# A change to a kernel

A Trainium2 kernel in Tile. Each change is traced through the code before it is run; then its result is given, and at the end why.

## The inputs

From the reference program:

~~~python
kernel_name = 'mk_conv_seq_d2_conv_nchw256_6d8f5b'
~~~

The reference program's inputs, by name, type and shape:

~~~text
x: float32 [4, 256, 64, 64]
L0_conv_wq: float32 [32, 256]
L0_conv_bq: float32 [32]
L0_conv_wk: float32 [32, 256]
L0_conv_bk: float32 [32]
L0_conv_wv: float32 [256, 256]
L0_conv_bv: float32 [256]
L0_conv_gamma: float32 [1]
L1_conv_gn1_w: float32 [256]
L1_conv_gn1_b: float32 [256]
L1_conv_f_w: float32 [96, 256]
L1_conv_f_b: float32 [96]
L1_conv_v_w: float32 [96, 256]
L1_conv_v_b: float32 [96]
L1_conv_proj_w: float32 [256, 96]
L1_conv_proj_b: float32 [256]
L1_conv_sim_alpha: float32 []
L1_conv_sim_beta: float32 []
L1_conv_ls1: float32 [256]
L1_conv_gn2_w: float32 [256]
L1_conv_gn2_b: float32 [256]
L1_conv_mlp_w1: float32 [1024, 256]
L1_conv_mlp_b1: float32 [1024]
L1_conv_mlp_w2: float32 [256, 1024]
L1_conv_mlp_b2: float32 [256]
L1_conv_ls2: float32 [256]
L1_conv_dw_w: float32 [256]
L1_conv_dw_g: float32 [256]
L1_conv_dw_b: float32 [256]
L1_conv_dw_m: float32 [256]
L1_conv_dw_v: float32 [256]
L1_conv_pw_w: float32 [256, 256]
L1_conv_pw_g: float32 [256]
L1_conv_pw_b: float32 [256]
L1_conv_pw_m: float32 [256]
L1_conv_pw_v: float32 [256]
~~~

## The kernel

This version passes the check below. Parts that the changes do not touch are left out, as marked.

~~~python
from contextlib import ExitStack
import concourse.bass as bass
import concourse.tile as tile
from concourse import mybir
from concourse.masks import make_identity
from concourse._compat import with_exitstack
F32 = mybir.dt.float32
AF = mybir.ActivationFunctionType
ALU = mybir.AluOpType
AX = mybir.AxisListType
P = 128
B, C, H, W = 4, 256, 64, 64
N = H * W
KC = C // P
NB = 512
NBLK = N // NB
XT = 1024
D = 32
HEADS, HD = 4, 24
ED = HEADS * HD
HID = 4 * C
GN_EPS = 1e-5
BN_EPS = 1e-3
L2_EPS = 1e-12
RG, GRP = 4, N // NB
LEAD, SLOTS = 9, 10
PC = [
    "gn1_w", "gn1_b", "gn2_w", "gn2_b", "ls1", "proj_b", "ls2", "mlp_b2",
    "dw_w", "dw_g", "dw_b", "dw_m", "dw_v", "pw_g", "pw_b", "pw_m", "pw_v",
]
PV = {"b1": 0, "f_b": 8, "bq": 9, "bk": 10, "alpha": 11, "beta": 12, "gamma": 13}
NPV = 14
K_H4, K_H64, K_BD, K_POOL = 0, 4, 68, 164
NK = 676
@with_exitstack
def attention_then_cluster_block(
    ctx: ExitStack,
    tc: tile.TileContext,
    x: bass.AP,
    wqk: bass.AP,
    wv: bass.AP,
    wfv: bass.AP,
    wproj: bass.AP,
    w1: bass.AP,
    w2: bass.AP,
    wpw: bass.AP,
    pc: bass.AP,
    pv: bass.AP,
    bv: bass.AP,
    v_b: bass.AP,
    consts: bass.AP,
    out: bass.AP,
):
    nc = tc.nc
    PSUM = bass.MemoryType.PSUM
    const = ctx.enter_context(tc.tile_pool(name="const", bufs=1))
    big = ctx.enter_context(tc.tile_pool(name="big", bufs=1))
    spool = ctx.enter_context(tc.tile_pool(name="spool", bufs=N // XT + SLOTS))
    work = ctx.enter_context(tc.tile_pool(name="work", bufs=2))
    small = ctx.enter_context(tc.tile_pool(name="small", bufs=2))
    ps_s = ctx.enter_context(tc.tile_pool(name="ps_s", bufs=2, space=PSUM))
    ps_a = ctx.enter_context(tc.tile_pool(name="ps_a", bufs=1, space=PSUM))
    ps_m = ctx.enter_context(tc.tile_pool(name="ps_m", bufs=2, space=PSUM))
    def load_x(b, t):
        xb = x[b].rearrange("(k p) h w -> p k (h w)", p=P)
        xt = spool.tile([P, KC, XT], F32, tag="s", name=f"x_{b}_{t}")
        for k in range(KC):
            nc.sync.dma_start(out=xt[:, k, :], in_=xb[:, k, t * XT : (t + 1) * XT])
        return xt
    def loaded(name, ap, shape):
        t = const.tile(shape, F32, name=name)
        nc.sync.dma_start(out=t, in_=ap)
        return t
    wqk_s = const.tile([P, KC, 2, D], F32, name="wqk_s")
    for k in range(KC):
        nc.sync.dma_start(out=wqk_s[:, k], in_=wqk[k * P : (k + 1) * P, :, :D])
    pv_s = loaded("pv_s", pv, [P, NPV])
    bqk_s = const.tile([P, 2], F32, name="bqk_s")
    for r in range(RG):
        nc.sync.dma_start(
            out=bqk_s[r * D : (r + 1) * D, :], in_=pv[:D, PV["bq"] : PV["bq"] + 2]
        )
    xs0 = [load_x(0, t) for t in range(2)]
    wv_s = loaded("wv_s", wv.rearrange("(k p) m -> p k m", p=P), [P, KC, C])
    gbv = const.tile([P, KC], F32, name="gbv")
    nc.sync.dma_start(out=gbv, in_=bv.rearrange("(k p) -> p k", p=P))
    xs0 += [load_x(0, t) for t in range(2, N // XT)]
    pc_s = loaded("pc_s", pc.rearrange("(k p) n -> p k n", p=P), [P, KC, len(PC)])
    h64 = loaded("h64", consts[:, K_H64:K_BD], [P, 64])
    pool_w = const.tile([P, 8, 32], F32, name="pool_w")
    nc.gpsimd.memset(pool_w, 0.0)
    nc.sync.dma_start(
        out=pool_w[:, :, :16], in_=consts[:, K_POOL : K_POOL + P].rearrange("p (j s) -> p j s", j=8)
    )
    wfv_l = spool.tile([P, KC, 2 * ED], F32, tag="s", name="wfv_l")
    nc.sync.dma_start(out=wfv_l, in_=wfv.rearrange("(k p) m -> p k m", p=P))
    mix = const.tile([P, KC, 2, 2 * ED + 32], F32, name="mix")
    for f in range(2):
        nc.gpsimd.tensor_copy(mix[:, :, f, 16 : 16 + 2 * ED], wfv_l)
    fvb = const.tile([P, 2 * ED], F32, name="fvb")
    nc.sync.dma_start(out=fvb[:, ED:], in_=v_b.partition_broadcast(P))
    wproj_s = const.tile([ED + 1, C], F32, name="wproj_s")
    nc.sync.dma_start(out=wproj_s[:ED], in_=wproj)
    ipb = PC.index("proj_b")
    nc.sync.dma_start(out=wproj_s[ED:, :], in_=pc[:, ipb : ipb + 1].rearrange("c o -> o c"))
    w1_s = loaded("w1_s", w1.rearrange("(k p) m -> p k m", p=P), [P, KC, HID])
    w2_s = loaded("w2_s", w2.rearrange("(k p) m -> p k m", p=P), [P, HID // P, C])
    wpw_s = loaded("wpw_s", wpw.rearrange("(k p) m -> p k m", p=P), [P, KC, C])
    ident = const.tile([P, P], F32, name="ident")
    make_identity(nc, ident)
    ones = const.tile([P, P], F32, name="ones")
    nc.gpsimd.memset(ones, 1.0)
    avg = const.tile([P, P], F32, name="avg")
    nc.gpsimd.memset(avg, 1.0 / P)
    left = const.tile([P, P], F32, name="left")
    nc.vector.tensor_tensor(left, ident, avg, ALU.subtract)
    rank = const.tile([P, 4], F32, name="rank")
    for m in range(4):
        nc.gpsimd.memset(rank[:, m : m + 1], 4.0 - m)
    def par(name, k=None):
        i = PC.index(name)
        return pc_s[:, :, i] if k is None else pc_s[:, k, i : i + 1]
    def pvc(name, p=P, off=0):
        i = PV[name] + off
        return pv_s[:p, i : i + 1]
    def rsqrt(dst, src, eps, meanwhile=lambda: None):
        nc.vector.tensor_scalar(dst, src, eps, None, ALU.add)
        nc.scalar.activation(dst, dst, AF.Sqrt)
        meanwhile()
        nc.vector.reciprocal(dst, dst)
    dw_d = const.tile([P, KC], F32, name="dw_d")
    dw_e = const.tile([P, KC], F32, name="dw_e")
    pw_s = const.tile([P, KC], F32, name="pw_s")
    pw_e = const.tile([P, KC], F32, name="pw_e")
    lsb1 = const.tile([P, KC], F32, name="lsb1")
    ab = const.tile([P, 2], F32, name="ab")
    fb_w = const.tile([ED, P], F32, name="fb_w")
    wf_t = const.tile([ED, C], F32, name="wf_t")
    W_A, W_CD = w1_s[:, 0, : HID // 2], w1_s[:, 0, HID // 2 :]
    W_B, W_D = w1_s[:, 1, : HID // 2], w1_s[:, 1, HID // 2 :]
    def derived():
        for s, e, g, v, m, b_ in (
            (dw_d, dw_e, "dw_g", "dw_v", "dw_m", "dw_b"),
            (pw_s, pw_e, "pw_g", "pw_v", "pw_m", "pw_b"),
        ):
            rsqrt(s, par(v), BN_EPS)
            nc.vector.tensor_tensor(s, s, par(g), ALU.mult)
            nc.vector.tensor_tensor(e, s, par(m), ALU.mult)
            nc.vector.tensor_tensor(e, par(b_), e, ALU.subtract)
        nc.vector.tensor_tensor(dw_d, dw_d, par("dw_w"), ALU.mult)
        nc.vector.tensor_tensor(lsb1, par("ls2"), par("mlp_b2"), ALU.mult)
        nc.vector.tensor_tensor(lsb1, lsb1, dw_d, ALU.mult)
        nc.vector.tensor_tensor(dw_e, dw_e, lsb1, ALU.add)
        nc.gpsimd.tensor_tensor(W_CD, W_CD, W_D, ALU.add)
        nc.gpsimd.tensor_scalar(W_D, W_D, -1.0, None, ALU.mult)
        nc.vector.tensor_scalar(gbv, gbv, pvc("gamma"), None, ALU.mult)
        nc.vector.tensor_scalar(ab, pv_s[:, PV["alpha"] : PV["alpha"] + 2], 0.5, None, ALU.mult)
        tps = ps_m.tile([P, NB], F32, tag="m", name="wf_p")
        for k in range(KC):
            nc.tensor.transpose(
                tps[:ED, k * P : (k + 1) * P], mix[:, k, 0, 16 : 16 + ED], ident
            )
        nc.tensor.matmul(tps[:, C : C + ED], fb_w, ident[:ED, :ED], start=True, stop=True)
        nc.vector.tensor_copy(wf_t, tps[:ED, :C])
        nc.vector.tensor_copy(fvb[:, :ED], tps[:, C : C + ED])
    gab = const.tile([P, 2 * KC], F32, name="gab")
    probe = const.tile([P, 1], F32, name="probe")
    nc.gpsimd.memset(probe, 1.0)
    def table(f):
        nc.scalar.activation(probe, probe, f)
    def group_norm(b, which, stats, fill, meanwhile=lambda: None):
        nm = f"{which}_{b}"
        mv = small.tile([P, 2], F32, tag="mv", name=f"mv_{nm}")
        nc.vector.bn_aggr(mv, stats.rearrange("p i s -> p (i s)"))
        ps1 = ps_a.tile([P, NB], F32, tag="a0", name=f"gnm_{nm}")
        nc.tensor.matmul(ps1[:, 0:1], left, mv[:, 0:1], start=True, stop=True)
        nc.tensor.matmul(ps1[:, 1:2], avg, mv[:, 0:1], start=True, stop=True)
        fill(1)
        dv = small.tile([P, 2], F32, tag="dv", name=f"dv_{nm}")
        nc.vector.tensor_copy(dv, ps1[:, 0:2])
        nc.vector.scalar_tensor_tensor(
            mv[:, 1:2], dv[:, 0:1], dv[:, 0:1], mv[:, 1:2], ALU.mult, ALU.add
        )
        nc.vector.tensor_scalar(dv[:, 1:2], dv[:, 1:2], -1.0, None, ALU.mult)
        ps2 = ps_a.tile([P, NB], F32, tag="a1", name=f"gnv_{nm}")
        nc.tensor.matmul(ps2[:, 0:1], avg, mv[:, 1:2], start=True, stop=True)
        rstd = small.tile([P, 1], F32, tag="rstd", name=f"rstd_{nm}")
        rsqrt(rstd, ps2[:, 0:1], GN_EPS, meanwhile)
        fill(3 if which == "gn1" else 1)
        if which == "gn2":
            table(AF.Gelu_apprx_tanh)
        ga = small.tile([P, KC], F32, tag="ga", name=f"ga_{nm}")
        gb = small.tile([P, KC], F32, tag="gb", name=f"gb_{nm}")
        nc.vector.tensor_scalar(ga, par(f"{which}_w"), rstd, None, ALU.mult)
        nc.vector.scalar_tensor_tensor(gb, ga, dv[:, 1:2], par(f"{which}_b"), ALU.mult, ALU.add)
        return ga, gb
    def block(tiles, k, nb):
        o = (nb % 2) * NB
        return tiles[nb // 2][:, k, o : o + NB]
    class Parts:
        pass
    def attention(b, xs):
        own = {}
        stats = small.tile([P, 2 * NBLK, 6], F32, tag="stats", name=f"st1_{b}")
        cells = small.tile([P, KC, NBLK, 4], F32, tag="cells", name=f"cells_{b}")
        qs, slots, mxs, accs, tops, rdens, ts = {}, {}, {}, {}, {}, {}, {}
        def k_half(i):
            if i == 0:
                own["k"] = big.tile([P, GRP, P], F32, tag="k", name=f"k_{b}")
            ps = ps_m.tile([P, 2, 2, P], F32, tag="m", name=f"kp_{b}_{i}")
            for t in range(2):
                for k in range(KC):
                    for r in range(RG):
                        nc.tensor.matmul(
                            ps[r * D : (r + 1) * D, t],
                            wqk_s[:, k, 1],
                            xs[2 * i + t][:, k].rearrange("p (g r n) -> p r g n", g=2, r=RG)[:, r],
                            start=(k == 0),
                            stop=(k == KC - 1),
                        )
            nc.scalar.activation(
                own["k"][:, 4 * i : 4 * i + 4, :].rearrange("p (t g) n -> p t g n", t=2),
                ps,
                AF.Identity,
                bias=bqk_s[:, 1:2],
            )
        vps = {}
        def v_half(i):
            if i == 0:
                own["v"] = big.tile([P, N // P, C], F32, tag="v", name=f"v_{b}")
            if i % 2 == 0:
                vps[0] = ps_m.tile([P, 2, C], F32, tag="m", name=f"vp_{b}_{i // 2}")
# ... lines 233 to 241 left out
            if i % 2:
                nc.scalar.copy(own["v"][:, i - 1 : i + 1, :], vps[0])
        def v_pair(i):
            v_half(2 * i)
            v_half(2 * i + 1)
        def q_four(i):
            ps = ps_m.tile([P, NB], F32, tag="m", name=f"qp_{b}_{i}")
            for k in range(KC):
                for r in range(RG):
                    nc.tensor.matmul(
                        ps[r * D : (r + 1) * D],
                        wqk_s[:, k, 0],
                        block(xs, k, 4 * i + r),
                        start=(k == 0),
                        stop=(k == KC - 1),
                    )
            own["q"] = work.tile([P, NB], F32, tag="q4", bufs=1, name=f"q4_{b}_{i}")
            nc.scalar.activation(own["q"], ps, AF.Identity, bias=bqk_s[:, 0:1])
        def q_block(nb, dma=nc.scalar):
            qs[nb] = work.tile([P, NB], F32, tag="q", name=f"q_{b}_{nb}")
            r = nb % 4
            for g in range(RG):
                dma.dma_start(
                    out=qs[nb][g * D : (g + 1) * D], in_=own["q"][r * D : (r + 1) * D]
                )
        def score(u, hooks=None, later=None):
            nb, g = divmod(u, GRP)
            q_s, k_s = qs[nb], own["k"]
            s = slots[u] = spool.tile([P, RG, NB], F32, tag="s", name=f"s_{b}_{u}")
            halves = [
                ps_s.tile([P, 2, NB], F32, tag="s", name=f"sc_{b}_{u}_{h}") for h in range(2)
            ]
            for r in range(RG):
                rows = slice(r * D, (r + 1) * D)
                nc.tensor.matmul(
                    halves[r // 2][:, r % 2, :], k_s[rows, g, :], q_s[rows, :], start=True, stop=True
                )
            if g == 0:
                tops[nb] = work.tile([P, 2, NB], F32, tag="top", bufs=1, name=f"top_{b}_{nb}")
            top = tops[nb]
            if hooks is not None:
                nc.scalar.copy(s[:, 0:2, :], halves[0])
                hooks.append(lambda: nc.scalar.copy(s[:, 2:4, :], halves[1]))
                for h in range(1 if g == 0 else 0, 2):
                    for i in range(2):
                        later.append(
                            lambda h=h, i=i: nc.vector.tensor_tensor(
                                top[:, i], s[:, i] if g == 0 else top[:, i], s[:, 2 * h + i], ALU.max
                            )
                        )
                return
            nc.scalar.copy(s[:, 0:2, :], halves[0])
            if g == 0:
                nc.vector.tensor_tensor(top, halves[1], s[:, 0:2, :], ALU.max)
            else:
                nc.vector.tensor_tensor(top, halves[1], top, ALU.max)
            nc.scalar.copy(s[:, 2:4, :], halves[1])
            if g:
                nc.vector.tensor_tensor(top, halves[0], top, ALU.max)
        def fold(nb):
            top = tops[nb]
            nc.vector.tensor_tensor(top[:, 0], top[:, 0], top[:, 1], ALU.max)
        def across(nb, tag="w2"):
            top = tops.pop(nb)
            tp = ps_m.tile([P, 4, P], F32, tag="m", name=f"tt_{b}_{nb}")
            for j in range(4):
                nc.tensor.transpose(tp[:, j, :], top[:, 0, j * P : (j + 1) * P], ident)
            mx = small.tile([P, 4], F32, tag="mx", name=f"mx_{b}_{nb}")
            nc.vector.tensor_reduce(mx, tp, AX.X, ALU.max)
            dg = work.tile([P, 4, P], F32, tag=tag, bufs=1, name=f"dg_{b}_{nb}")
            nc.vector.tensor_tensor(
                dg,
                ident.unsqueeze(1).to_broadcast([P, 4, P]),
                mx.unsqueeze(2).to_broadcast([P, 4, P]),
                ALU.mult,
            )
            return dg
        def spread(nb, dg):
            mxs[nb] = ps_m.tile([P, NB], F32, tag="m", name=f"mb_{b}_{nb}")
            nc.tensor.matmul(
                mxs[nb], ones, dg.rearrange("p j n -> p (j n)"), start=True, stop=True
            )
        def exps(u):
            nb, g = divmod(u, GRP)
            s = slots[u]
            if g == 0:
                accs[nb] = work.tile([P, 2, NB], F32, tag="acc", bufs=1, name=f"acc_{b}_{nb}")
            acc = accs[nb]
            for h in range(2):
                sh = s[:, 2 * h : 2 * h + 2, :]
                nc.vector.tensor_tensor(
                    sh, sh, mxs[nb].unsqueeze(1).to_broadcast([P, 2, NB]), ALU.subtract
                )
                nc.scalar.activation(sh, sh, AF.Exp)
            if g == 0:
                nc.gpsimd.tensor_tensor(acc, s[:, 0:2], s[:, 2:4], ALU.add)
            else:
                for h in range(2):
                    nc.gpsimd.tensor_tensor(acc, acc, s[:, 2 * h : 2 * h + 2], ALU.add)
        def weigh(u, av, quarter):
            g = u % GRP
            for c in range(KC):
                nc.tensor.matmul(
                    av[c],
                    own["v"][:, RG * g + quarter, c * P : (c + 1) * P],
                    slots[u][:, quarter, :],
                    start=(g == 0 and quarter == 0),
                    stop=(g == GRP - 1 and quarter == RG - 1),
                )
        def gather(nb):
            acc = accs.pop(nb)
            rdens[nb] = work.tile([P, NB], F32, tag="rden", bufs=1, name=f"rden_{b}_{nb}")
            nc.gpsimd.tensor_tensor(rdens[nb], acc[:, 0], acc[:, 1], ALU.add)
        def clear(nb, av):
            ts[nb] = work.tile([P, KC, NB], F32, tag="t", bufs=1, name=f"t_{b}_{nb}")
            nc.scalar.activation(ts[nb][:, 0], av[0], AF.Identity, scale=pvc("gamma"))
            nc.vector.tensor_scalar(ts[nb][:, 1], av[1], pvc("gamma"), None, ALU.mult)
        def total(nb):
            den = ps_m.tile([P, NB], F32, tag="m", name=f"den_{b}_{nb}")
            nc.tensor.matmul(den, ones, rdens[nb], start=True, stop=True)
            nc.scalar.copy(rdens[nb], den)
        def inverse(nb, pieces):
            for i in pieces:
                r = rdens[nb][:, i * P : (i + 1) * P]
                nc.vector.reciprocal(r, r)
        def add(nb):
            t_s, rden = ts.pop(nb), rdens.pop(nb)
            nc.gpsimd.tensor_tensor(
                t_s, t_s, rden.unsqueeze(1).to_broadcast([P, KC, NB]), ALU.mult
            )
            o = (nb % 2) * NB
            yb = xs[nb // 2][:, :, o : o + NB]
            nc.gpsimd.tensor_tensor(yb, yb, t_s, ALU.add)
        def seen(nb):
            for c in range(KC):
                nc.vector.bn_stats(stats[:, 2 * nb + c, :], block(xs, c, nb))
        def pooled(nb):
            o = (nb % 2) * NB
            nc.vector.tensor_reduce(
                cells[:, :, nb, :],
                xs[nb // 2][:, :, o : o + NB].rearrange("p k (h a w) -> p k a h w", h=8, a=4),
                AX.XY,
                ALU.add,
            )
        units = NBLK * GRP
        half = {}
        def alone():
            nc.vector.tensor_scalar(fb_w, ones[:ED], pvc("f_b", ED), None, ALU.mult)
            k_half(0)
            q_four(0)
            q_block(0, nc.gpsimd)
            q_block(1, nc.gpsimd)
            for i in range(4):
                v_pair(i)
            for u in range(GRP):
                if u == RG - 1:
                    k_half(1)
                hooks, maxima = [], []
                score(u, hooks, maxima)
                for f in hooks + maxima:
                    f()
                v_pair(u + 4)
            fold(0)
            for i in range(GRP + 4, GRP + 6):
                v_pair(i)
            half["dg"] = across(0)
            v_pair(GRP + 6)
            spread(0, half["dg"])
            v_pair(GRP + 7)
            exps(0)
            score(GRP)
        def maximum():
            half["dg"] = across(0, "rden")
        def first():
            spread(0, half["dg"])
        at = {(u, 0): u + LEAD for u in range(units - LEAD)}
        if b:
            for i in range(6):
                del at[i, 0]
            at.update({divmod(3 * i + 2, RG): GRP + i for i in range(7)})
        def due(u, quarter):
            p = at.get((u, quarter))
            if p is not None:
                score(p)
                if p % GRP == GRP - 1:
                    fold(p // GRP)
        def weighting(ahead, fill, early):
            dg, av = None, None
            biased = {u: (i // KC, i % KC) for i, u in enumerate((3, 4, 5, 6, 20, 28, 36, 44))}
            for u in range(units):
                nb, g = divmod(u, GRP)
                more = nb + 1 < NBLK
                if g == 0:
                    av = [
                        ps_a.tile([P, NB], F32, tag=f"a{c}", name=f"av{c}_{b}_{nb}")
                        for c in range(KC)
                    ]
                if g + 1 < GRP:
                    exps(u + 1)
                else:
                    gather(nb)
                p = u + LEAD
                if u == 0 and not b:
                    weigh(u, av, 0)
                    weigh(u, av, 1)
                due(u, 0)
                if p - units > 1:
                    ahead()
                if g == GRP - 1 and more:
                    spread(nb + 1, dg)
                    exps(u + 1)
                if u or b:
                    weigh(u, av, 0)
                    due(u, 1)
                    weigh(u, av, 1)
                if nb:
                    if g == 0:
                        total(nb - 1)
                    elif g < 3:
                        inverse(nb - 1, (2 * g - 2, 2 * g - 1))
                    elif g == 3:
                        add(nb - 1)
                    elif g == 5:
                        seen(nb - 1)
                    elif g == 7:
                        pooled(nb - 1)
                due(u, 2)
                weigh(u, av, 2)
                if g == GRP - 2 and more:
                    dg = across(nb + 1)
                due(u, 3)
                weigh(u, av, 3)
                if u == 1:
                    early()
                if u in biased:
# ... lines 477 to 479 left out
                    )
                if u == 2 * GRP + 1:
                    q_four(1)
                if g == 3 and nb + 2 < NBLK:
                    q_block(nb + 2)
                if g == GRP - 1 and more:
                    clear(nb, av)
            nb = NBLK - 1
            table(AF.Sqrt)
            den = ps_m.tile([P, NB], F32, tag="m", name=f"den_{b}_{nb}")
            for j in range(4):
                nc.tensor.matmul(
                    den[j * D : (j + 1) * D, :P],
                    ones[:, :D],
                    rdens[nb][:, j * P : (j + 1) * P],
                    start=True,
                    stop=True,
                )
            fill(2)
            t_s = work.tile([P, KC, NB], F32, tag="t", bufs=1, name=f"t_{b}_{nb}")
            rec = t_s[:, 1, :P]
            nc.vector.reciprocal(rec, den[:, :P])
            inv = ps_m.tile([P, NB], F32, tag="m", name=f"inv_{b}_{nb}")
            for j in range(4):
                nc.tensor.matmul(
                    inv[:, j * P : (j + 1) * P],
                    ident[:, j * D : j * D + 1].to_broadcast([P, P]),
                    rec,
                    start=True,
                    stop=True,
                )
            rden = rdens[nb]
            nc.scalar.copy(rden, inv)
            fill(6)
            for c in range(KC):
                yb = block(xs, c, nb)
                nc.vector.tensor_tensor(t_s[:, c], av[c], rden, ALU.mult)
                nc.vector.scalar_tensor_tensor(
                    yb, t_s[:, c], pvc("gamma"), yb, ALU.mult, ALU.add
                )
            seen(nb)
            return stats, cells, lambda: pooled(nb)
        parts = Parts()
        parts.xs, parts.alone, parts.weighting = xs, alone, weighting
        parts.score, parts.fold, parts.q_block = score, fold, q_block
        parts.maximum, parts.first, parts.exps = maximum, first, exps
        parts.projections = [lambda i=i: v_half(i) for i in range(N // P)]
        parts.projections[26:26] = [lambda: k_half(0), lambda: q_four(0), lambda: k_half(1)]
        return parts
    h64_q = h64[:ED].rearrange("p (q h m) -> p q h m", q=4, h=HEADS)
    def cluster(b, ys, stats, cells, rest, fill, gelu):
        pool = small.tile([P, KC, 4, 4], F32, tag="pool", bufs=1, name=f"pool_{b}")
        def pooling():
            rest()
            rows = cells.rearrange("p k (r two) a -> p k r two a", two=2)
            nc.vector.tensor_tensor(pool, rows[:, :, :, 0], rows[:, :, :, 1], ALU.add)
            nc.vector.tensor_scalar(pool, pool, 1.0 / 256, None, ALU.mult)
        ga, gb = group_norm(b, "gn1", stats, fill, pooling)
        xns = {}
        def norm(nb):
            xns[nb] = xn = work.tile(
                [P, KC, NB], F32, tag=("t", "acc")[nb % 2], bufs=1, name=f"xn1_{b}_{nb}"
            )
            for k in range(KC):
                dst = xn[:, k, :].rearrange("p (f h w) -> p f h w", f=2, h=8)
                src = block(ys, k, nb).rearrange("p (h f w) -> p f h w", h=8, f=2)
                a, s = ga[:, k : k + 1], gb[:, k : k + 1]
                if nb < 2 and k == 0:
                    nc.vector.tensor_scalar(dst, src, a, s, ALU.mult, ALU.add)
                else:
                    nc.scalar.activation(dst, src, AF.Identity, scale=a, bias=s)
        for k in range(KC):
            nc.vector.tensor_scalar(
                pool[:, k], pool[:, k], ga[:, k : k + 1], gb[:, k : k + 1], ALU.mult, ALU.add
            )
        pcen = ps_a.tile([P, NB], F32, tag="a0", name=f"pcen_{b}")
        for k in range(KC):
            nc.tensor.matmul(
                pcen[:ED, :16],
                mix[:, k, 0, 16 : 16 + ED],
                pool[:, k].rearrange("p r a -> p (r a)"),
                start=(k == 0),
                stop=(k == KC - 1),
            )
        cen = small.tile([P, 2, 2, 2, 2], F32, tag="cen", bufs=1, name=f"cen_{b}")
        for fh in range(2):
            nc.vector.tensor_scalar(
                cen[:ED, fh],
                pcen[:ED, fh * 8 : (fh + 1) * 8].rearrange("p (i f j) -> p f i j", i=2, f=2),
                pvc("f_b", ED),
                None,
                ALU.add,
            )
        cen = cen.rearrange("p a b c d -> p (a b c d)")
        scr = work.tile([P, 2 * NB], F32, tag="top", bufs=1, name=f"scr_{b}")
# ... lines 575 to 580 left out
        nc.vector.tensor_tensor(
            cbd[:ED, 0].rearrange("p (q h m) -> p q h m", q=4, h=HEADS),
            cen[:ED].rearrange("p (q m) -> p q m", q=4).unsqueeze(2).to_broadcast([ED, 4, HEADS, 4]),
            h64_q,
            ALU.mult,
# ... lines 586 to 589 left out
        wc = ps_a.tile([P, 4, 64], F32, tag="a1", name=f"wc_{b}")
        lens = ps_a.tile([P, NB], F32, tag="a0", name=f"len_{b}")
# ... lines 592 to 606 left out
        dot_b = small.tile([P, 64], F32, tag="dotb", bufs=1, name=f"dotb_{b}")
# ... lines 608 to 610 left out
        vf = [
            spool.tile([P, 2, 4, 2 * ED], F32, tag="s", name=f"vf_{b}_{i}") for i in range(4)
        ]
        prns = [small.tile([P, 64], F32, tag="prn", name=f"prn_{b}_{f}") for f in range(2)]
        sgs = [
            work.tile([P, NB // 2], F32, tag=f"w{f}", bufs=1, name=f"sg_{b}_{f}") for f in range(2)
        ]
        sim = spool.tile([P, 8, 4, 32], F32, tag="s", name=f"sim_{b}")
        nc.gpsimd.memset(sim[:, :, :, 16:], 0.0)
        nc.gpsimd.memset(sim[:, :, :, 16:17], 1.0)
        def folded(t):
            return t.rearrange("p (q j s) -> p q j s", q=2, j=8)
        def quad(t):
            return t.rearrange("p (c m) -> p c m", m=4)
        def over_m(t):
            return t.unsqueeze(2).to_broadcast([P, 64, 4])
        def similar(f, meanwhile=lambda: None):
            sg = sgs[f]
            rsqrt(prns[f], prns[f], L2_EPS, meanwhile)
            table(AF.Gelu_apprx_tanh)
            nc.vector.tensor_tensor(quad(sg), quad(sg), over_m(prns[f]), ALU.mult)
            nc.scalar.activation(sg, sg, AF.Tanh, scale=ab[:, 0:1], bias=ab[:, 1:2])
            if f == 0:
                gelu(0)
                table(AF.Sqrt)
        def largest(f):
            sg, o, best = sgs[f], oh[:, f * 256 : (f + 1) * 256], bests[f]
            nc.vector.tensor_scalar(sg, sg, 0.5, 0.5, ALU.mult, ALU.add)
            nc.vector.tensor_reduce(best, quad(sg), AX.X, ALU.max)
            nc.vector.tensor_tensor(quad(o), quad(sg), over_m(best), ALU.is_equal)
            nc.vector.tensor_tensor(
                quad(o), quad(o), rank.unsqueeze(1).to_broadcast([P, 64, 4]), ALU.mult
            )
        def weights(f):
            sg, o, best = sgs[f], oh[:, f * 256 : (f + 1) * 256], bests[f]
            nc.vector.tensor_reduce(best, quad(o), AX.X, ALU.max)
            nc.vector.tensor_tensor(quad(o), quad(o), over_m(best), ALU.is_equal)
            own = slice(2 * f, 2 * f + 2)
            s = sim[:, :, own, :16].rearrange("p j q s -> p q j s")
            nc.vector.tensor_tensor(s, folded(sg), folded(o), ALU.mult)
        later = {6: lambda: similar(0), 7: lambda: (largest(0), weights(0))}
        def heads(nb):
            fh, o = nb // 4, nb % 4
            f = vf[nb // 2][:, nb % 2, :, :ED]
            (nc.gpsimd if nb < NBLK - 1 else nc.vector).tensor_tensor(f, f, f, ALU.mult)
            nc.vector.tensor_reduce(
                prns[fh].rearrange("p (q j h) -> p q j h", q=2, j=8)[:, :, 2 * o : 2 * o + 2],
                f.rearrange("p (g j) (h e) -> p g j h e", g=2, h=HEADS),
                AX.X,
                ALU.add,
            )
        for nb in range(NBLK):
# ... lines 663 to 668 left out
            ps = ps_s.tile([P, 2, 2, C], F32, tag="s", name=f"fv_{b}_{nb}")
# ... lines 670 to 696 left out
        agg_p = ps_a.tile([P, NB], F32, tag="a0", name=f"agg_{b}")
        def summed(w, first):
            for j in range(8):
                for q in range(4):
                    nc.tensor.matmul(
                        agg_p[q * 32 : (q + 1) * 32, :ED],
                        w(j, q),
                        vf[2 * (q // 2) + j // 4][:, (j // 2) % 2, 2 * (q % 2) + j % 2, ED:],
                        start=(first and j == 0),
                        stop=(not first and j == 7),
                    )
# ... lines 708 to 716 left out
        cnt_p = ps_a.tile([P, NB], F32, tag="a1", name=f"cnt_{b}")
# ... lines 718 to 731 left out
        sim_t = work.tile([P, 2, NB], F32, tag="t", bufs=1, name=f"simt_{b}")
        def turned(hb):
            tp = ps_s.tile([P, 2, NB], F32, tag="s", name=f"tp_{b}_{hb}")[:, 0, :]
            for j in range(4):
                nc.tensor.transpose(
                    tp[:, j * P : (j + 1) * P],
                    sim[:, 4 * hb + j].rearrange("p q s -> p (q s)"),
                    ident,
                )
            nc.scalar.copy(sim_t[:, hb], tp)
        turned(0)
        aggt = ps_a.tile([P, NB], F32, tag="a1", name=f"aggt_{b}")
# ... lines 744 to 753 left out
        gp = ps_a.tile([P, NB], F32, tag="a0", name=f"gp_{b}")
# ... lines 755 to 761 left out
        g_s = work.tile([P, C], F32, tag="acc", bufs=1, name=f"g_{b}")
        nc.scalar.copy(g_s, gp[:, :C])
        fill(1)
        stats2 = small.tile([P, 2 * NBLK, 6], F32, tag="stats", name=f"st2_{b}")
        pieces = {}
        def seen(hb, c):
            for q in range(4):
                nc.vector.bn_stats(stats2[:, 4 * q + 2 * hb + c, :], pieces[hb, c, q])
        def products(hb, c, qs):
            if c == 0:
                two = [
                    ps_s.tile([P, 2, NB], F32, tag="s", name=f"op_{b}_{hb}_{c}_{f}")
# ... lines 774 to 776 left out
            else:
                ops = {
                    q: ps_a.tile([P, NB], F32, tag=f"a{q % 2}", name=f"op_{b}_{hb}_{c}_{q}")
# ... lines 780 to 790 left out
            for q in qs:
# ... lines 792 to 803 left out
                else:
                    add = work.tile(
                        [P, NB], F32, tag=f"w{(4 * hb + q) % 3}", bufs=1, name=f"cl_{b}_{hb}_{q}"
                    )
                    nc.scalar.activation(add, ops[q], AF.Identity, scale=par("ls1", c))
# ... lines 809 to 824 left out
        fill(5)
        return stats2
    def late_block(b, y, gab):
        nb = NBLK - 1
        ob = out[b].rearrange("(k p) h w -> p k (h w)", p=P)
        held = {}
        def begin():
            held["x"] = spool.tile([P, 2, KC, NB], F32, tag="s", name=f"xl_{b}")
            held["y"] = spool.tile([P, 2, KC, NB], F32, tag="s", name=f"yl_{b}")
# ... lines 834 to 844 left out
        def hidden(j):
            return held["h", j // 4][:, j % 4]
        def first(j, k):
            if k == 0:
                if j % 4 == 0:
                    held["h", j // 4] = spool.tile([P, 4, NB], F32, tag="s", name=f"hl_{b}_{j}")
                held["p"] = ps_m.tile([P, NB], F32, tag="m", name=f"hlp_{b}_{j}")
            x = held["x"]
            nc.tensor.matmul(
                held["p"],
                w1_s[:, k, j * P : (j + 1) * P],
                x[:, 1, 0] if k and j >= 4 else x[:, 0, k],
                start=(k == 0),
                stop=(k == KC - 1),
            )
            if k:
                nc.scalar.activation(hidden(j), held["p"], AF.Identity, bias=pvc("b1", P, j))
        def gelu(i):
            for j in range(4 * i, 4 * i + 4):
                nc.scalar.activation(hidden(j), hidden(j), AF.Gelu_apprx_tanh)
        def second(j, c):
            if j == 0:
                held["a", c] = ps_m.tile([P, NB], F32, tag="m", name=f"mol_{b}_{c}")
            nc.tensor.matmul(
                held["a", c],
                w2_s[:, j, c * P : (c + 1) * P],
                hidden(j),
                start=(j == 0),
                stop=(j == HID // P - 1),
            )
            if j == HID // P - 1:
                t = work.tile([P, NB], F32, tag=f"w{c}", bufs=1, name=f"tl_{b}_{c}")
# ... lines 877 to 885 left out
        def last(c, k):
            if k == 0:
                held["p"] = ps_m.tile([P, NB], F32, tag="m", name=f"pwl_{b}_{c}")
            x = held["x"]
            nc.tensor.matmul(
                held["p"],
                wpw_s[:, k, c * P : (c + 1) * P],
                x[:, 1, k],
                start=(k == 0),
                stop=(k == KC - 1),
            )
            if k:
                nc.scalar.activation(
                    x[:, 0, c],
                    held["p"],
                    AF.Relu,
                    scale=pw_s[:, c : c + 1],
                    bias=pw_e[:, c : c + 1],
                )
                nc.sync.dma_start(out=ob[:, c, nb * NB : (nb + 1) * NB], in_=x[:, 0, c])
        todo = [lambda j=j, k=k: first(j, k) for j in range(8) for k in range(KC)]
        todo += [lambda j=j, c=c: second(j, c) for j in range(8) for c in range(KC)]
        todo += [lambda: None]
        todo += [lambda c=c, k=k: last(c, k) for c in range(KC) for k in range(KC)]
        return begin, todo, gelu
    def mlp(b, ys, stats2, fill, nxt, blocks):
        w_bcd, w_bac, w_abcd = (
            work.tile([P, HID // 2], F32, tag=f"w{i}", bufs=1, name=f"{n}_{b}")
            for i, n in enumerate(("w_bcd", "w_bac", "w_abcd"))
        )
        nc.gpsimd.tensor_tensor(w_abcd, W_CD, W_A, ALU.subtract)
        nc.gpsimd.tensor_tensor(w_bac, w_abcd, W_D, ALU.add)
        nc.gpsimd.tensor_tensor(w_bcd, W_B, w_abcd, ALU.subtract)
        ga, gb = group_norm(b, "gn2", stats2, fill)
        fill(N)
        ob = out[b].rearrange("(k p) h w -> p k (h w)", p=P)
        pairs = {}
        HB = NB // 2
        def norm(nb, eng):
            pairs[nb] = pr = spool.tile([P, 2, KC, NB], F32, tag="s", name=f"xn2_{b}_{nb}")
            def scaled(k):
                nc.vector.tensor_scalar(
                    pr[:, 0, k, :],
                    block(ys, k, nb),
                    ga[:, k : k + 1],
                    gb[:, k : k + 1],
                    ALU.mult,
                    ALU.add,
                )
            e, f, g, h = quarters(pr[:, 0])
            t2, t4, t3, _ = quarters(pr[:, 1])
            scaled(0)
            eng.tensor_tensor(f, f, e, ALU.subtract)
            scaled(1)
            eng.tensor_tensor(t2, h, f, ALU.subtract)
            eng.tensor_tensor(t3, e, t2, ALU.subtract)
            eng.tensor_tensor(t4, t2, g, ALU.subtract)
        def quarters(t):
            return t[:, 0, :HB], t[:, 0, HB:], t[:, 1, :HB], t[:, 1, HB:]
        def last(nb):
            zs = pairs.pop(nb)
            ps = ps_s.tile([P, 2, NB], F32, tag="s", name=f"pw_{b}_{nb}")
            for c in range(KC):
                for k in range(KC):
                    nc.tensor.matmul(
                        ps[:, c, :],
                        wpw_s[:, k, c * P : (c + 1) * P],
                        zs[:, 1, k, :],
                        start=(k == 0),
                        stop=(k == KC - 1),
                    )
            def out_c(c):
                o_s = zs[:, 0, c, :]
                nc.scalar.activation(
                    o_s, ps[:, c, :], AF.Relu, scale=pw_s[:, c : c + 1], bias=pw_e[:, c : c + 1]
                )
                nc.sync.dma_start(out=ob[:, c, nb * NB : (nb + 1) * NB], in_=o_s)
            for c in range(KC):
                hooks.append(lambda c=c: out_c(c))
# ... lines 965 to 968 left out
        def product(out, w, j, x):
            nc.tensor.matmul(out, w[:, j * P : (j + 1) * P], x, start=True, stop=True)
        def second(nb, acc, hs, j):
            for i in range(2):
                jj = j + HID // P // 2 * i
                for c in range(KC):
                    yield nc.tensor.matmul(
                        acc[c],
                        w2_s[:, jj, c * P : (c + 1) * P],
                        hs[:, i],
                        start=(j == 0 and i == 0),
                        stop=(j == HID // P // 2 - 1 and i == 1),
                    )
        def first(nb, j, todo):
            e, f, g, h = quarters(pairs[nb][:, 0])
            t2, t4, t3, _ = quarters(pairs[nb][:, 1])
            hs = work.tile([P, 2, NB], F32, tag=("t", "acc")[j % 2], bufs=1, name=f"hs_{b}_{nb}_{j}")
            h1, h2, h3, h4 = quarters(hs)
            u = ps_m.tile([P, NB], F32, tag="m", name=f"hu_{b}_{nb}_{j}")[:, :HB]
            p = ps_m.tile([P, NB], F32, tag="m", name=f"hp_{b}_{nb}_{j}")[:, :HB]
            q = ps_s.tile([P, 2, NB], F32, tag="s", name=f"hq_{b}_{nb}_{j}")[:, 0, :HB]
            act = AF.Gelu_apprx_tanh
            lo, hi = pvc("b1", P, j), pvc("b1", P, j + 4)
            def gelu(dst, src, bias):
                nc.scalar.activation(dst, src, act, bias=bias)
            def mo(n):
                for _ in range(n):
                    next(todo, None)
            def plus(dst, ps, term):
                nc.vector.tensor_tensor(dst, ps, term, ALU.add)
            product(p, W_A, j, e)
# ... lines 1000 to 1028 left out
            def relu(c):
                nc.scalar.activation(
                    pairs[nb][:, 1, c, :],
                    block(ys, c, nb),
                    AF.Relu,
                    scale=dw_d[:, c : c + 1],
                    bias=dw_e[:, c : c + 1],
                )
# ... lines 1037 to 1043 left out
        def hook():
            while hooks:
                hooks.pop(0)()
        def rest(n):
            for _ in range(min(n, len(maxima))):
                maxima.pop(0)()
# ... lines 1050 to 1054 left out
        for nb in range(blocks):
            for j in range(4):
                hs = first(nb, j, todo)
                if j == 0:
                    if nb:
                        finish(nb - 1, acc)
                    acc = [
                        ps_a.tile([P, NB], F32, tag=f"a{c}", name=f"mo{c}_{b}_{nb}")
# ... lines 1063 to 1072 left out
        for _ in range(2):
# ... lines 1074 to 1079 left out
        for _ in todo:
# ... lines 1081 to 1089 left out
        if blocks < NBLK:
            y = []
            for k in range(KC):
                y.append(work.tile([P, NB], F32, tag=f"w{k}", bufs=1, name=f"y_{b}_{k}"))
# ... lines 1094 to 1097 left out
    def filler(todo):
        def fill(n):
            for _ in range(min(n, len(todo))):
                todo.pop(0)()
        return fill
# ... lines 1103 to 1109 left out
            def ahead():
                if nxt and len(xs1) < N // XT:
                    xs1.append(load_x(b + 1, len(xs1)))
                elif late and not begun:
                    begun.append(begin())
# ... lines 1115 to 1120 left out
def _laid_out(i):
    import numpy as np
    f = np.float32
    def T(a):
        return np.ascontiguousarray(np.asarray(a).T)
# ... lines 1126 to 1144 left out
    cst[:ED, K_H64 : K_H64 + 64] = np.tile(np.repeat(h4, 4, axis=1), (1, 4))
# ... lines 1146 to 1166 left out
def kernel(**inputs):
# ... lines 1168 to 1171 left out
    for name, a in _laid_out(inputs).items():
        arrays[f"in_{name}"] = a
        args.append(
            nc.dram_tensor(f"in_{name}", a.shape, mybir.dt.from_np(a.dtype), kind="ExternalInput").ap()
        )
    args.append(nc.dram_tensor("out_0", (B, C, H, W), F32, kind="ExternalOutput").ap())
# ... lines 1178 to 1182 left out
~~~

## The check

Each version is built for the chip and then run in the instruction-level simulator with its race detector on. The run must end, and the outputs must be finite and agree with the reference within bounds. A version can fail by a data race, a semaphore race, a deadlock, NaN or inf, wrong values, a read of memory that it has not written, or a refusal by the build. The simulator fills memory that was never written with NaN and refuses most reads of bytes that still belong to an earlier tile. Tile gives a tile its slot at its first write; tiles of one tag take their slots in the order in which the code first writes them, while other ready work may be reordered; a deadlock over slots is found when the kernel is built. The race detector takes semaphore waits and drains, with what follows from them, as order. Queue order serves between TensorE's matmuls and transposes, except in the row-tile case below; on another engine it does not order a compute instruction's write after an earlier compute instruction's read, whatever the distance. It also counts as data races, when nothing orders them, two engines on one PSUM bank and 32-partition quadrant, reads included; two matmuls from different row tiles of one tiling mode into one bank and quadrant; and two Pool instructions in which different Q7 cores both read or both write the same 16 partitions, the cores being counted from each operand's start partition. A wait on an engine's compute instruction covers its earlier compute instructions. Most reads of SBUF or PSUM bytes last written under another tensor's name are refused, padding included.

## Change 1, to the kernel above

~~~diff
--- before.py
+++ after.py
@@ -23,7 +23,7 @@
 BN_EPS = 1e-3
 L2_EPS = 1e-12
 RG, GRP = 4, N // NB
-LEAD, SLOTS = 9, 10
+LEAD, SLOTS = 10, 10
 PC = [
     "gn1_w", "gn1_b", "gn2_w", "gn2_b", "ls1", "proj_b", "ls2", "mlp_b2",
     "dw_w", "dw_g", "dw_b", "dw_m", "dw_v", "pw_g", "pw_b", "pw_m", "pw_v",
@@ -56,11 +56,17 @@
     const = ctx.enter_context(tc.tile_pool(name="const", bufs=1))
     big = ctx.enter_context(tc.tile_pool(name="big", bufs=1))
     spool = ctx.enter_context(tc.tile_pool(name="spool", bufs=N // XT + SLOTS))
+    swap = ctx.enter_context(tc.tile_pool(name="swap", bufs=1))
     work = ctx.enter_context(tc.tile_pool(name="work", bufs=2))
     small = ctx.enter_context(tc.tile_pool(name="small", bufs=2))
     ps_s = ctx.enter_context(tc.tile_pool(name="ps_s", bufs=2, space=PSUM))
     ps_a = ctx.enter_context(tc.tile_pool(name="ps_a", bufs=1, space=PSUM))
     ps_m = ctx.enter_context(tc.tile_pool(name="ps_m", bufs=2, space=PSUM))
+    dram = ctx.enter_context(tc.tile_pool(name="dram", bufs=2, space=bass.MemoryType.DRAM))
+    def everywhere(dst, rows, shape, name):
+        d = dram.tile([NB], F32, tag="row", name=f"row_{name}")
+        nc.sync.dma_start(out=d.rearrange("(a b) -> a b", a=shape), in_=rows)
+        nc.sync.dma_start(out=dst, in_=d.partition_broadcast(P))
     def load_x(b, t):
         xb = x[b].rearrange("(k p) h w -> p k (h w)", p=P)
         xt = spool.tile([P, KC, XT], F32, tag="s", name=f"x_{b}_{t}")
@@ -92,19 +98,21 @@
     nc.sync.dma_start(
         out=pool_w[:, :, :16], in_=consts[:, K_POOL : K_POOL + P].rearrange("p (j s) -> p j s", j=8)
     )
-    wfv_l = spool.tile([P, KC, 2 * ED], F32, tag="s", name="wfv_l")
-    nc.sync.dma_start(out=wfv_l, in_=wfv.rearrange("(k p) m -> p k m", p=P))
-    mix = const.tile([P, KC, 2, 2 * ED + 32], F32, name="mix")
-    for f in range(2):
-        nc.gpsimd.tensor_copy(mix[:, :, f, 16 : 16 + 2 * ED], wfv_l)
+    own_w = {}
+    def load_mix(b):
+        own_w["mix"] = swap.tile([P, KC, 2, 2 * ED + 32], F32, tag="mix", name=f"mix_{b}")
+        for f in range(2):
+            nc.sync.dma_start(
+                out=own_w["mix"][:, :, f, 16 : 16 + 2 * ED],
+                in_=wfv.rearrange("(k p) m -> p k m", p=P),
+            )
+    load_mix("first")
     fvb = const.tile([P, 2 * ED], F32, name="fvb")
     nc.sync.dma_start(out=fvb[:, ED:], in_=v_b.partition_broadcast(P))
     wproj_s = const.tile([ED + 1, C], F32, name="wproj_s")
     nc.sync.dma_start(out=wproj_s[:ED], in_=wproj)
     ipb = PC.index("proj_b")
     nc.sync.dma_start(out=wproj_s[ED:, :], in_=pc[:, ipb : ipb + 1].rearrange("c o -> o c"))
-    w1_s = loaded("w1_s", w1.rearrange("(k p) m -> p k m", p=P), [P, KC, HID])
-    w2_s = loaded("w2_s", w2.rearrange("(k p) m -> p k m", p=P), [P, HID // P, C])
     wpw_s = loaded("wpw_s", wpw.rearrange("(k p) m -> p k m", p=P), [P, KC, C])
     ident = const.tile([P, P], F32, name="ident")
     make_identity(nc, ident)
@@ -134,10 +142,18 @@
     pw_e = const.tile([P, KC], F32, name="pw_e")
     lsb1 = const.tile([P, KC], F32, name="lsb1")
     ab = const.tile([P, 2], F32, name="ab")
-    fb_w = const.tile([ED, P], F32, name="fb_w")
     wf_t = const.tile([ED, C], F32, name="wf_t")
-    W_A, W_CD = w1_s[:, 0, : HID // 2], w1_s[:, 0, HID // 2 :]
-    W_B, W_D = w1_s[:, 1, : HID // 2], w1_s[:, 1, HID // 2 :]
+    fb_w = pv_s[:ED, PV["f_b"] : PV["f_b"] + 1].to_broadcast([ED, P])
+    def load_mlp(b):
+        w1_s = own_w["w1"] = swap.tile([P, KC, HID], F32, tag="w1", name=f"w1_{b}")
+        w2_s = own_w["w2"] = swap.tile([P, HID // P, C], F32, tag="w2", name=f"w2_{b}")
+        nc.sync.dma_start(out=w1_s, in_=w1.rearrange("(k p) m -> p k m", p=P))
+        nc.sync.dma_start(out=w2_s, in_=w2.rearrange("(k p) m -> p k m", p=P))
+        own_w["q"] = w_a, w_cd, w_b, w_d = [
+            w1_s[:, k, h * HID // 2 : (h + 1) * HID // 2] for k in range(KC) for h in range(2)
+        ]
+        nc.gpsimd.tensor_tensor(w_cd, w_cd, w_d, ALU.add)
+        nc.gpsimd.tensor_scalar(w_d, w_d, -1.0, None, ALU.mult)
     def derived():
         for s, e, g, v, m, b_ in (
             (dw_d, dw_e, "dw_g", "dw_v", "dw_m", "dw_b"),
@@ -151,14 +167,12 @@
         nc.vector.tensor_tensor(lsb1, par("ls2"), par("mlp_b2"), ALU.mult)
         nc.vector.tensor_tensor(lsb1, lsb1, dw_d, ALU.mult)
         nc.vector.tensor_tensor(dw_e, dw_e, lsb1, ALU.add)
-        nc.gpsimd.tensor_tensor(W_CD, W_CD, W_D, ALU.add)
-        nc.gpsimd.tensor_scalar(W_D, W_D, -1.0, None, ALU.mult)
         nc.vector.tensor_scalar(gbv, gbv, pvc("gamma"), None, ALU.mult)
         nc.vector.tensor_scalar(ab, pv_s[:, PV["alpha"] : PV["alpha"] + 2], 0.5, None, ALU.mult)
         tps = ps_m.tile([P, NB], F32, tag="m", name="wf_p")
         for k in range(KC):
             nc.tensor.transpose(
-                tps[:ED, k * P : (k + 1) * P], mix[:, k, 0, 16 : 16 + ED], ident
+                tps[:ED, k * P : (k + 1) * P], own_w["mix"][:, k, 0, 16 : 16 + ED], ident
             )
         nc.tensor.matmul(tps[:, C : C + ED], fb_w, ident[:ED, :ED], start=True, stop=True)
         nc.vector.tensor_copy(wf_t, tps[:ED, :C])
@@ -267,7 +281,8 @@
         def score(u, hooks=None, later=None):
             nb, g = divmod(u, GRP)
             q_s, k_s = qs[nb], own["k"]
-            s = slots[u] = spool.tile([P, RG, NB], F32, tag="s", name=f"s_{b}_{u}")
+            pool, tag = (swap, "w1") if u % (SLOTS + 1) == SLOTS else (spool, "s")
+            s = slots[u] = pool.tile([P, RG, NB], F32, tag=tag, name=f"s_{b}_{u}")
             halves = [
                 ps_s.tile([P, 2, NB], F32, tag="s", name=f"sc_{b}_{u}_{h}") for h in range(2)
             ]
@@ -316,6 +331,32 @@
                 ALU.mult,
             )
             return dg
+        def spare():
+            if "w2" not in own:
+                own["w2"] = swap.tile([P, 3, P], F32, tag="w2", name=f"few_{b}")
+                nc.gpsimd.memset(own["w2"], 0.0)
+            return own["w2"]
+        def highest(nb):
+            top = tops.pop(nb)
+            fl = top[:, 1]
+            nc.vector.transpose(fl, top[:, 0])
+            low = spare()[:, nb % 2]
+            mx = low[:, :16]
+            nc.vector.tensor_reduce(mx, fl.rearrange("p (c n) -> p c n", n=D), AX.X, ALU.max)
+            four = low[:D, D : D + 64].rearrange("p (r c) -> p r c", r=4)
+            for r in range(4):
+                nc.vector.tensor_copy(four[:, r], mx[r * D : (r + 1) * D])
+            one = low[:D, 3 * D : 4 * D]
+            nc.vector.tensor_reduce(
+                one[:, :16], low[:D, D : D + 64].rearrange("p (r c) -> p c r", r=4), AX.X, ALU.max
+            )
+            nc.vector.transpose(low[:D, :D], one)
+            mb = work.tile([P, NB], F32, tag="w2", bufs=1, name=f"mr_{b}_{nb}")
+            everywhere(mb, low[:16, :D], 16, f"mx_{b}_{nb}")
+            return mb
+        def known(nb, mb):
+            mxs[nb] = ps_m.tile([P, NB], F32, tag="m", name=f"mb_{b}_{nb}")
+            nc.scalar.copy(mxs[nb], mb)
         def spread(nb, dg):
             mxs[nb] = ps_m.tile([P, NB], F32, tag="m", name=f"mb_{b}_{nb}")
             nc.tensor.matmul(
@@ -358,12 +399,17 @@
             nc.vector.tensor_scalar(ts[nb][:, 1], av[1], pvc("gamma"), None, ALU.mult)
         def total(nb):
             den = ps_m.tile([P, NB], F32, tag="m", name=f"den_{b}_{nb}")
-            nc.tensor.matmul(den, ones, rdens[nb], start=True, stop=True)
-            nc.scalar.copy(rdens[nb], den)
-        def inverse(nb, pieces):
-            for i in pieces:
-                r = rdens[nb][:, i * P : (i + 1) * P]
-                nc.vector.reciprocal(r, r)
+            for j in range(4):
+                nc.tensor.matmul(
+                    den[j * D : (j + 1) * D, :P],
+                    ones[:, :D],
+                    rdens[nb][:, j * P : (j + 1) * P],
+                    start=True,
+                    stop=True,
+                )
+            rec = spare()[:, 2]
+            nc.vector.reciprocal(rec, den[:, :P])
+            everywhere(rdens[nb], rec[::D], 4, f"rd_{b}_{nb}")
         def add(nb):
             t_s, rden = ts.pop(nb), rdens.pop(nb)
             nc.gpsimd.tensor_tensor(
@@ -386,7 +432,6 @@
         units = NBLK * GRP
         half = {}
         def alone():
-            nc.vector.tensor_scalar(fb_w, ones[:ED], pvc("f_b", ED), None, ALU.mult)
             k_half(0)
             q_four(0)
             q_block(0, nc.gpsimd)
@@ -418,7 +463,9 @@
         if b:
             for i in range(6):
                 del at[i, 0]
-            at.update({divmod(3 * i + 2, RG): GRP + i for i in range(7)})
+            at.update({divmod(3 * i + 2, RG): GRP + i for i in range(8)})
+        else:
+            at[0, 2], at[0, 0] = at[0, 0], GRP + 1
         def due(u, quarter):
             p = at.get((u, quarter))
             if p is not None:
@@ -426,7 +473,7 @@
                 if p % GRP == GRP - 1:
                     fold(p // GRP)
         def weighting(ahead, fill, early):
-            dg, av = None, None
+            mb, av = None, None
             biased = {u: (i // KC, i % KC) for i, u in enumerate((3, 4, 5, 6, 20, 28, 36, 44))}
             for u in range(units):
                 nb, g = divmod(u, GRP)
@@ -441,6 +488,9 @@
                 else:
                     gather(nb)
                 p = u + LEAD
+                if u == units - 1:
+                    load_mix(b)
+                    load_mlp(b)
                 if u == 0 and not b:
                     weigh(u, av, 0)
                     weigh(u, av, 1)
@@ -448,7 +498,6 @@
                 if p - units > 1:
                     ahead()
                 if g == GRP - 1 and more:
-                    spread(nb + 1, dg)
                     exps(u + 1)
                 if u or b:
                     weigh(u, av, 0)
@@ -457,8 +506,6 @@
                 if nb:
                     if g == 0:
                         total(nb - 1)
-                    elif g < 3:
-                        inverse(nb - 1, (2 * g - 2, 2 * g - 1))
                     elif g == 3:
                         add(nb - 1)
                     elif g == 5:
@@ -468,8 +515,10 @@
                 due(u, 2)
                 weigh(u, av, 2)
                 if g == GRP - 2 and more:
-                    dg = across(nb + 1)
+                    known(nb + 1, mb)
                 due(u, 3)
+                if g == GRP - 3 and more:
+                    mb = highest(nb + 1)
                 weigh(u, av, 3)
                 if u == 1:
                     early()
@@ -535,7 +584,7 @@
             nc.vector.tensor_tensor(pool, rows[:, :, :, 0], rows[:, :, :, 1], ALU.add)
             nc.vector.tensor_scalar(pool, pool, 1.0 / 256, None, ALU.mult)
         ga, gb = group_norm(b, "gn1", stats, fill, pooling)
-        xns = {}
+        xns, mix = {}, own_w["mix"]
         def norm(nb):
             xns[nb] = xn = work.tile(
                 [P, KC, NB], F32, tag=("t", "acc")[nb % 2], bufs=1, name=f"xn1_{b}_{nb}"
@@ -852,7 +901,7 @@
             x = held["x"]
             nc.tensor.matmul(
                 held["p"],
-                w1_s[:, k, j * P : (j + 1) * P],
+                own_w["w1"][:, k, j * P : (j + 1) * P],
                 x[:, 1, 0] if k and j >= 4 else x[:, 0, k],
                 start=(k == 0),
                 stop=(k == KC - 1),
@@ -867,7 +916,7 @@
                 held["a", c] = ps_m.tile([P, NB], F32, tag="m", name=f"mol_{b}_{c}")
             nc.tensor.matmul(
                 held["a", c],
-                w2_s[:, j, c * P : (c + 1) * P],
+                own_w["w2"][:, j, c * P : (c + 1) * P],
                 hidden(j),
                 start=(j == 0),
                 stop=(j == HID // P - 1),
@@ -909,6 +958,8 @@
         todo += [lambda c=c, k=k: last(c, k) for c in range(KC) for k in range(KC)]
         return begin, todo, gelu
     def mlp(b, ys, stats2, fill, nxt, blocks):
+        W_A, W_CD, W_B, W_D = own_w["q"]
+        w2_s = own_w["w2"]
         w_bcd, w_bac, w_abcd = (
             work.tile([P, HID // 2], F32, tag=f"w{i}", bufs=1, name=f"{n}_{b}")
             for i, n in enumerate(("w_bcd", "w_bac", "w_abcd"))
~~~

### Trace

1. Hunks in order.
 - `LEAD` goes 9→10; `SLOTS` stays 10.
 - New pool `swap` (bufs=1, tags `mix`, `w1`, `w2`).
 - New DRAM pool (tag `row`, bufs=2) and `everywhere`: a DMA into DRAM, then a broadcast DMA out.
 - `load_mix` replaces `wfv_l` and the Pool copies.
 - `w1_s`/`w2_s` leave `const`; `load_mlp` reloads and recombines them for each batch.
 - `fb_w` becomes a broadcast view of `pv_s`.
 - `derived` loses two Pool instructions.
 - `score` puts units with `u % 11 == 10` into `swap` tag `w1`.
 - `spare`, `highest` and `known` replace `across`/`spread` inside `weighting`.
 - `total` takes the reciprocal on 128 columns and broadcasts; `inverse` goes.
 - The `at` table changes. `load_mix(b)`/`load_mlp(b)` come at `u == units - 1`.
 - `cluster`, `late_block` and `mlp` read through `own_w`.

2. Score order. `units` is 64. For b=0, `alone` scores 0..7 and then `score(GRP)`, which is 8. The tuple assignment evaluates its right side first, so `at[0,2]` = 10 and `at[0,0]` = 9; `(1,0)` gives 11, and `(53,0)` gives 63. Every unit appears once. For b>0, the deletions remove 10..15 and the update adds 8..15 at (0,2),(1,1),(2,0),(2,3),(3,2),(4,1),(5,0),(5,3); `(6,0)` gives 16. Complete and ascending.

3. Do the spool slots hold? bufs = 4+10 = 14. At the start of u, units u..u+10 are live: eleven consecutive, of which exactly one is 10 mod 11. That leaves ten in `spool` plus four x tiles, 14. At u=0, b=0, unit 9 is the tenth spool unit and unit 10 goes to `w1`. Unit 21 is written at u=11, after `weigh(10)`. At b=1, (5,3): units 5..15 minus 10 make ten. At u=56, units 56..63 are live (54 was the last swap unit): 8+4, and one x load makes 13. At u=60, 4+4+4 = 12. No wait here points at later code.

4. Slot `w1` sequence: `s_0_10, 21, 32, 43, 54, w1_0, s_1_10`, and so on. `w1_0` is written at u=63, after unit 54's last `weigh`. `s_1_10` comes at (2,0) of batch 1, after `mlp(0)` in the code. Could a late block still need the `w1` tile of its own batch? It indexes `own_w["w1"]` when its lambda runs; the printed `fill` calls in `weighting` follow the loop, hence follow the next batch's `load_mlp`. It then reads the next batch's `w1` tile, with the same contents. Parts of `late_block` and its driver are left out, so this rests on the printed calls.

5. Recombined weights: the list order is k0h0, k0h1, k1h0, k1h1, unpacked as a, cd, b, d, and `mlp` unpacks `W_A, W_CD, W_B, W_D`. This matches the removed slices. `w_cd += w_d` and then `w_d *= -1` are a read followed by a write on Pool, both over partitions 0..127; Tile tracks the write after the read on `w1_b` and emits the wait. Each load rewrites the whole tile, so nothing is negated twice.

6. Slot `w2`: `few_b` is first written by the memset in `highest(1)` at u=5. `total(0)` follows at u=8, the last `highest(7)` comes at u=53 and `total(6)` at u=56. The tail uses `t_s` instead. `w2_b` at u=63 therefore waits only on earlier work, and the DMA fills all of its [128, 8, 256]. Both bytes and names are settled.

7. Mix: each new `mix_b` has columns 16..207 loaded by DMA. Columns 0..15 and 208..223 need a writer in every batch. No printed const-level line ever wrote them in the passing code, and `cen` is per batch; the writers in `cluster` are left out, so no fault can be drawn. `derived` reads `mix_first`, and `cluster` binds `mix_b` after the load.

8. `highest(nb+1)` arithmetic. Is the fold done first? Unit 8nb+15 is scored at u=8nb+5, quarter 0 (or (5,3) for nb=0, b>0), and `due` folds there; `highest` comes after `due(u, 3)` in that same u. The Trainium skill's VectorE page says a DVE transpose is independent 32×32 blocks, so `fl[32r+i, 32c+j] = top[32r+j, 32c+i]`. The reduction gives mx[32r+i, c] for column 32c+i. `four` moves quadrants to partitions 0..31, with one SBUF input each, so the two-input quadrant hang does not arise. `one[i, c]` is the maximum over r; its columns 16..31 hold the memset zeros, so the 32×32 transpose reads written bytes. `low[c, i]` is then column 32c+i, and rows 0..15 flatten to 512 values in order. The regions 0:32, 32:96 and 96:128 do not overlap within one instruction.

9. `top` has bufs=1: the next top is first written at g=6, after `highest` at g=5 has issued; Tile holds it for the transpose and the reduction. `q_block(nb+2)` at g=3 precedes the earlier first use at g=6.

10. `known` at g=6: ScalarE writes fp32 into a PSUM tile, which the skill's PSUM page allows (4-byte dtype). Its source `mb` is fully written by the broadcast DMA. The `m` tag has two buffers: `mxs[nb]` is read last by `exps(8nb+7)`, issued at the start of that same u, so one slot is busy and the other is open. `exps(u+1)` at g=7 reads `mxs[nb+1]`, already assigned. At g=0, `den` takes the other slot and `total` releases it.

11. `total`: four matmuls with K=128 into partitions 32j, columns 0..127 of one bank. They share the full row tile and differ in column quadrant, so each `start=True` clears its own quadrant, and no two row tiles meet. The reciprocal reads all 128 written rows. `rec[::D]` takes rows 0, 32, 64, 96 by stepping the DMA's dim 0; the skill's DMA rule forbids whole-partition steps only in non-leading dims. d[128j+n] is column 128j+n. `rdens` is overwritten by DMA after the matmuls read it, and `add` at g=3 reads it as a tracked tile.

12. `everywhere` puts two DMAs on one queue. Queue order alone would not order them, as the skill's DMA page warns. `d` is a pool tile, however, so Tile places the read after the write's completion. The 1-D DRAM tile is unusual, but no printed rule refuses it. PSUM is not a DMA operand here: `mb`, `rec` and `low` are all SBUF.

13. `fb_w` as a step-0 stationary operand has the same form as the tail's `ident[:, ...].to_broadcast([P, P])`. It reads `pv_s`, loaded at the start, and gives f_b in every output row, as the filled tile did. Space: 8 KiB each for `w1`/`w2` and the mix bytes move from `const` to `swap`, and `fb_w`'s 512 bytes go; SBUF does not grow.

14. Weighing: no certain fault is found. The riskiest new access is the DRAM round trip, closed by `d = dram.tile(...)` being a tracked tile. Next is the shared `w1` slot, closed by `u % (SLOTS + 1) == SLOTS` matching eleven live units. The residual risk is in left-out lines and in builder acceptance of the 1-D DRAM tile or the stepped partition slice. The forecast is a pass.

Verdict before the run: it passes the check (chance of passing: 75 in 100).

### Result

The version passed the check.

## Why change 1 passed

A near version deadlocked:

~~~text
DeadlockException: Deadlock detected!
Tile rec_3_0_11621 (needed by I-11622, InstReciprocal from kernel.py::370) is waiting for a slot of tag 'w0' of pool 'work' (bufs=1); all of that tag's slots are held by y_2_0_11348.
Tile sc_3_19_0_11675 (needed by I-11677, InstMatmult from kernel.py::276) is waiting for a slot of tag 's' of pool 'ps_s' (bufs=2); all of that tag's slots are held by sc_3_18_0_11650, sc_3_18_1_11651.
If the tiles on a line above must be live at the same time, raise bufs= for their tag or give some of them another tag.
  line 1186, in kernel: with tile.TileContext(nc) as tc:
~~~

From that version to this one (the hunks that bear on the fault; 16 others are left out):

~~~diff
--- before.py
+++ after.py
@@ -57,4 +57,5 @@
     big = ctx.enter_context(tc.tile_pool(name="big", bufs=1))
     spool = ctx.enter_context(tc.tile_pool(name="spool", bufs=N // XT + SLOTS))
+    swap = ctx.enter_context(tc.tile_pool(name="swap", bufs=1))
     work = ctx.enter_context(tc.tile_pool(name="work", bufs=2))
     small = ctx.enter_context(tc.tile_pool(name="small", bufs=2))
@@ -135,8 +143,16 @@
     lsb1 = const.tile([P, KC], F32, name="lsb1")
     ab = const.tile([P, 2], F32, name="ab")
-    fb_w = const.tile([ED, P], F32, name="fb_w")
     wf_t = const.tile([ED, C], F32, name="wf_t")
-    W_A, W_CD = w1_s[:, 0, : HID // 2], w1_s[:, 0, HID // 2 :]
-    W_B, W_D = w1_s[:, 1, : HID // 2], w1_s[:, 1, HID // 2 :]
+    fb_w = pv_s[:ED, PV["f_b"] : PV["f_b"] + 1].to_broadcast([ED, P])
+    def load_mlp(b):
+        w1_s = own_w["w1"] = swap.tile([P, KC, HID], F32, tag="w1", name=f"w1_{b}")
+        w2_s = own_w["w2"] = swap.tile([P, HID // P, C], F32, tag="w2", name=f"w2_{b}")
+        nc.sync.dma_start(out=w1_s, in_=w1.rearrange("(k p) m -> p k m", p=P))
+        nc.sync.dma_start(out=w2_s, in_=w2.rearrange("(k p) m -> p k m", p=P))
+        own_w["q"] = w_a, w_cd, w_b, w_d = [
+            w1_s[:, k, h * HID // 2 : (h + 1) * HID // 2] for k in range(KC) for h in range(2)
+        ]
+        nc.gpsimd.tensor_tensor(w_cd, w_cd, w_d, ALU.add)
+        nc.gpsimd.tensor_scalar(w_d, w_d, -1.0, None, ALU.mult)
     def derived():
         for s, e, g, v, m, b_ in (
@@ -317,4 +332,30 @@
             )
             return dg
+        def spare():
+            if "w2" not in own:
+                own["w2"] = swap.tile([P, 3, P], F32, tag="w2", name=f"few_{b}")
+                nc.gpsimd.memset(own["w2"], 0.0)
+            return own["w2"]
+        def highest(nb):
+            top = tops.pop(nb)
+            fl = top[:, 1]
+            nc.vector.transpose(fl, top[:, 0])
+            low = spare()[:, nb % 2]
+            mx = low[:, :16]
+            nc.vector.tensor_reduce(mx, fl.rearrange("p (c n) -> p c n", n=D), AX.X, ALU.max)
+            four = low[:D, D : D + 64].rearrange("p (r c) -> p r c", r=4)
+            for r in range(4):
+                nc.vector.tensor_copy(four[:, r], mx[r * D : (r + 1) * D])
+            one = low[:D, 3 * D : 4 * D]
+            nc.vector.tensor_reduce(
+                one[:, :16], low[:D, D : D + 64].rearrange("p (r c) -> p c r", r=4), AX.X, ALU.max
+            )
+            nc.vector.transpose(low[:D, :D], one)
+            mb = work.tile([P, NB], F32, tag="w2", bufs=1, name=f"mr_{b}_{nb}")
+            everywhere(mb, low[:16, :D], 16, f"mx_{b}_{nb}")
+            return mb
+        def known(nb, mb):
+            mxs[nb] = ps_m.tile([P, NB], F32, tag="m", name=f"mb_{b}_{nb}")
+            nc.scalar.copy(mxs[nb], mb)
         def spread(nb, dg):
             mxs[nb] = ps_m.tile([P, NB], F32, tag="m", name=f"mb_{b}_{nb}")
@@ -367,12 +408,7 @@
                     stop=True,
                 )
-            rec = work.tile([P, P], F32, tag="w0", bufs=1, name=f"rec_{b}_{nb}")
+            rec = spare()[:, 2]
             nc.vector.reciprocal(rec, den[:, :P])
-            for j in range(4):
-                for g in range(4):
-                    nc.sync.dma_start(
-                        out=rdens[nb][g * D : (g + 1) * D, j * P : (j + 1) * P],
-                        in_=rec[j * D : (j + 1) * D],
-                    )
+            everywhere(rdens[nb], rec[::D], 4, f"rd_{b}_{nb}")
         def add(nb):
             t_s, rden = ts.pop(nb), rdens.pop(nb)
@@ -452,4 +489,7 @@
                     gather(nb)
                 p = u + LEAD
+                if u == units - 1:
+                    load_mix(b)
+                    load_mlp(b)
                 if u == 0 and not b:
                     weigh(u, av, 0)
~~~

The easiest place to break was the short-lived reciprocal tile in `total`. `mlp` makes `y` with `work.tile([P, NB], F32, tag=f"w{k}", bufs=1, ...)`, so it takes `w0` and `w1`. The message shows `y_2_0_11348` still holding `w0` while batch 3 needs `rec_3_0_11621`. The near version made `rec` with `tag="w0", bufs=1`: one slot, whose holder was not yet released when `total(0)` needed it. The deciding rule, that a tile waits until its tag has a free slot, is in the message; `bufs=1` is in the code. The held `sc_3_18` halves are likely downstream, with Vector stuck at the reciprocal.

Here `rec = spare()[:, 2]` takes no `work` slot. `few_b` has `swap` tag `w2`, takes its slot in `highest(1)` at u=5, and is reused by every `total` up to `total(6)` at u=56. `load_mlp(b)` takes that slot at u=63, after those uses. The earlier `w2` tile is read by `mlp`, which comes before `highest(1)` of the next batch. The late block reads through `own_w["w2"]`; the printed `fill` calls in `weighting` come after the loop, when the name points to the new tile. `mb` in `work` tag `w2` also avoids `y`, whose tags are `w0` and `w1`.

That deadlock was found at build, so no program of the near version reached a chip.

The trace in hindsight. Step 6 decided it: `few_b` holds `rec`, its last use is at u=56, and `w2_b` comes at u=63. Step 4 covers the late block's reads of `w1`; no step says that its reads of `w2` go through `own_w["w2"]` in the same way, or that `few_b` must wait for the earlier batch's `w2` tile. The trace never asked what held `work` tag `w0`, so it reached the safe home of `rec` without naming the danger of `w0`, where the near version put it; step 14 ranked the DRAM round trip first instead. Recounted and correct: ten `spool` units plus four x tiles make 14, and batch 1 scores 8 to 15 at the eight listed places. Step 7 rested on left-out `cluster` lines for columns 0 to 15 and 208 to 223, and step 4 partly on the left-out driver. The pass settles, for the simulator only, those columns, the 1-D DRAM tile and `rec[::D]`.

To carry over. When a change places a scratch tile in a `bufs=1` tag, list every tile of that tag that stays live across batches, and check that its last use comes before the scratch tile's first write.
